# Neighbour-max phase: when the scalar engine collects the second half of each tile's tally, across the working phases and the four drain phases

A Trainium2 kernel in raw Bass, reviewed for correctness before it was run.

## The reference

~~~python
import numpy as np
import jax
import jax.numpy as jnp
def _softmax(x, axis=-1):
    return jax.nn.softmax(x, axis=axis)
def _gelu(x):
    return jax.nn.gelu(x, approximate=True)
def _silu(x):
    return jax.nn.silu(x)
def _sigmoid(x):
    return jax.nn.sigmoid(x)
def _layernorm(x, axis=-1, eps=1e-5):
    m = jnp.mean(x, axis=axis, keepdims=True)
    v = jnp.var(x, axis=axis, keepdims=True)
    return (x - m) / jnp.sqrt(v + eps)
def _scatter_add(tgt, idx, src, axis=0):
    return tgt.at[idx].add(src)
def _segment_sum(src, seg, n):
    return jax.ops.segment_sum(src, seg, n)
kernel_name = 'mk_adj_resnorm_d4_adj_128_d11013'
def setup_inputs(seed: int = 0):
    np.random.seed(seed)
    _w = jnp.asarray
    def _rec_inputs():
        import jax
        import jax.numpy as jnp
        _gk = jax.random.key(seed)
        x = -0.000929 + 1 * jax.random.normal(jax.random.fold_in(_gk, 1), (8192, 128), jnp.float32)
        _a = jax.random.bernoulli(jax.random.fold_in(_gk, 2), 0.00195312, (8192, 8192))
        _a = jnp.logical_or(_a, jnp.swapaxes(_a, -1, -2))
        _a = jnp.logical_or(_a, jnp.eye(8192, dtype=bool))
        adj = _a.astype(jnp.int32)
        return x, adj
    x, adj = _rec_inputs()
    def _L0_gnn_setup():
        import jax
        import jax.numpy as jnp
        import numpy as np
        from jax import lax
        N = 8192
        F = 128
        CHUNK = 64
        key = jax.random.key(seed)
        kx, ka = jax.random.split(key)
        X = jax.random.normal(kx, (N, F), dtype=jnp.float32)
        adj = jax.random.randint(ka, (N, N), 0, 2, dtype=jnp.int32)
        return {'X': X, 'adj': adj}
    _L0_gnn_all = _L0_gnn_setup()
    _L0_gnn_in = {k: v for k, v in _L0_gnn_all.items() if k in ()}
    del _L0_gnn_all
    def _L1_gnn_setup():
        import jax, jax.numpy as jnp
        import numpy as np
        N = 8192
        IN = 128
        OUT = 128
        THR = 0.0001
        ALPHA = 0.2
        NEG = -1000000000.0
        key = jax.random.key(seed)
        k1, k2, k3, k4 = jax.random.split(key, 4)
        inp = jax.random.normal(k1, (N, IN), jnp.float32)
        W = jax.random.normal(k2, (IN, OUT), jnp.float32) * (1.414 * np.sqrt(2.0 / (IN + OUT)))
        a = jax.random.normal(k3, (2 * OUT, 1), jnp.float32) * (1.414 * np.sqrt(2.0 / (2 * OUT + 1)))
        adj = jax.random.randint(k4, (N, N), 0, 2, jnp.int32)
        return {'input': inp, 'W': W, 'a': a, 'adj': adj, 'M': N}
    _L1_gnn_all = _L1_gnn_setup()
    _L1_gnn_in = {k: v for k, v in _L1_gnn_all.items() if k in ('W', 'a', )}
    del _L1_gnn_all
    def _L2_gnn_setup():
        import jax, jax.numpy as jnp
        import numpy as np
        N = 8192
        IN_F = 128
        OUT_F = 128
        ALPHA = 0.2
        NEG_FILL = -9000000000000000.0
        key = jax.random.key(seed)
        k_adj, k_h, k_w, k_a = jax.random.split(key, 4)
        adj = jax.random.randint(k_adj, (N, N), 0, 2, dtype=jnp.int32)
        h = jax.random.normal(k_h, (N, IN_F), dtype=jnp.float32)
        W = jax.random.normal(k_w, (IN_F, OUT_F), dtype=jnp.float32) * (2.0 / (IN_F + OUT_F)) ** 0.5
        a = jax.random.normal(k_a, (2 * OUT_F, 1), dtype=jnp.float32) * (2.0 / (2 * OUT_F + 1)) ** 0.5
        return {'adj': adj, 'h': h, 'W': W, 'a': a}
    _L2_gnn_all = _L2_gnn_setup()
    _L2_gnn_in = {k: v for k, v in _L2_gnn_all.items() if k in ('W', 'a', )}
    del _L2_gnn_all
    def _L3_gnn_setup():
        import jax, jax.numpy as jnp
        import numpy as np
        NEG_INF = -1000000000.0
        key = jax.random.key(seed)
        k1, k2, k3, k4 = jax.random.split(key, 4)
        N, Fin, Fout = (8192, 128, 128)
        h = jax.random.normal(k1, (N, Fin), dtype=jnp.float32)
        adj = jax.random.randint(k2, (N, N), 0, 2, dtype=jnp.int32)
        W = jax.random.normal(k3, (Fin, Fout), dtype=jnp.float32) * (1.0 / np.sqrt(Fin))
        a = jax.random.normal(k4, (2 * Fout,), dtype=jnp.float32) * (1.0 / np.sqrt(2 * Fout))
        return {'h': h, 'adj': adj, 'W': W, 'a': a}
    _L3_gnn_all = _L3_gnn_setup()
    _L3_gnn_in = {k: v for k, v in _L3_gnn_all.items() if k in ('W', 'a', )}
    del _L3_gnn_all
    return {
        "x": x,
        "adj": adj,
        "L1_gnn_W": _L1_gnn_in["W"],
        "L1_gnn_a": _L1_gnn_in["a"],
        "L2_gnn_W": _L2_gnn_in["W"],
        "L2_gnn_a": _L2_gnn_in["a"],
        "L3_gnn_W": _L3_gnn_in["W"],
        "L3_gnn_a": _L3_gnn_in["a"],
    }
def reference(x, adj, L1_gnn_W, L1_gnn_a, L2_gnn_W, L2_gnn_a, L3_gnn_W, L3_gnn_a):
    import jax
    import jax.numpy as jnp
    def _L0_gnn_ref(X, adj):
        import jax
        import jax.numpy as jnp
        import numpy as np
        from jax import lax
        N = 8192
        F = 128
        CHUNK = 64
        neg = jnp.finfo(X.dtype).min
        mask = adj != 0
        n, f = X.shape
        def body(_, mrows):
            vals = jnp.max(jnp.where(mrows[:, :, None], X[None, :, :], neg), axis=1)
            has_nbr = jnp.any(mrows, axis=1)
            return (None, jnp.where(has_nbr[:, None], vals, jnp.zeros((), X.dtype)))
        _, out = lax.scan(body, None, mask.reshape(n // CHUNK, CHUNK, n))
        return out.reshape(n, f)
    def _L1_gnn_ref(input, W, a, adj, M):
        import jax, jax.numpy as jnp
        import numpy as np
        N = 8192
        IN = 128
        OUT = 128
        THR = 0.0001
        ALPHA = 0.2
        NEG = -1000000000.0
        h = input @ W
        a_src = a[:OUT, 0]
        a_dst = a[OUT:, 0]
        e = jax.nn.leaky_relu((h[:M] @ a_src)[:, None] + (h @ a_dst)[None, :], negative_slope=ALPHA)
        valid = (adj[:M] > 0) & (h.sum(axis=1) != 0)[None, :]
        att = jax.nn.softmax(jnp.where(valid, e, NEG), axis=1)
        att = jnp.where(valid, att, 0.0)
        L = valid.sum(axis=1).astype(h.dtype)
        top = att.max(axis=1)
        attention = jnp.where(att >= THR, att, 0.0) * L[:, None]
        attention = jnp.where((top > THR)[:, None], attention, 0.0)
        h_prime = attention @ h
        return jax.nn.elu(h[:M] + h_prime)
    def _L2_gnn_ref(adj, h, W, a):
        import jax, jax.numpy as jnp
        import numpy as np
        N = 8192
        IN_F = 128
        OUT_F = 128
        ALPHA = 0.2
        NEG_FILL = -9000000000000000.0
        Wh = h @ W
        Wh1 = Wh @ a[:OUT_F, :]
        Wh2 = Wh @ a[OUT_F:, :]
        e = jax.nn.leaky_relu(Wh1 + Wh2.T, ALPHA)
        attention = jnp.where(adj > 0, e, jnp.float32(NEG_FILL))
        attention = jax.nn.softmax(attention, axis=1)
        h_prime = attention @ Wh
        return jax.nn.elu(h_prime)
    def _L3_gnn_ref(h, adj, W, a):
        import jax, jax.numpy as jnp
        import numpy as np
        NEG_INF = -1000000000.0
        Fout = W.shape[1]
        Wh = h @ W
        a1, a2 = (a[:Fout], a[Fout:])
        s_key = Wh @ a1
        s_qry = Wh @ a2
        e = jax.nn.leaky_relu(s_qry[:, None] + s_key[None, :], negative_slope=0.2)
        scores = jnp.where(adj > 0, e, jnp.float32(NEG_INF))
        attention = jax.nn.softmax(scores, axis=1)
        h_prime = attention @ Wh
        return jax.nn.elu(h_prime)
    x = _layernorm(x + _L0_gnn_ref(x, adj), axis=-1)
    x = _layernorm(x + _L1_gnn_ref(x, L1_gnn_W, L1_gnn_a, adj, 8192), axis=-1)
    x = _layernorm(x + _L2_gnn_ref(adj, x, L2_gnn_W, L2_gnn_a), axis=-1)
    x = _layernorm(x + _L3_gnn_ref(x, adj, L3_gnn_W, L3_gnn_a), axis=-1)
    return x
_drawn_inputs = setup_inputs
def setup_inputs(seed=0):
    import zlib
    import numpy as np
    out = dict(_drawn_inputs(seed))
    spreads = {}
    factors = {}
    for name, (base, spread) in spreads.items():
        noise = np.random.default_rng([zlib.crc32(name.encode()), seed]).standard_normal(out[name].shape)
        drawn = base * np.exp(spread * noise) if base else spread * noise
        out[name] = jnp.asarray(drawn.astype(out[name].dtype))
    for name, factor in factors.items():
        out[name] = (out[name] * factor).astype(out[name].dtype)
    return out
~~~

## The kernel before

This version deadlocked:

~~~text
DeadlockException: Deadlock detected!
simulate(): machine quiescent with 11 timeline(s) still parked — deadlock:
  core 0 I-20568: parked on DeviceAcquire { device: Engine { engine: PE, component: WAIT_STAGE }, role: OTHER, parts: DeviceParts { mask: 65535, mode: 0 } }
  core 0 I-20568: parked on SemWait { wait: SyncWait { sync_type: semaphore, id: 121, ant_name: Some("lone_made"), wait_mode: sem_ge_imm, wait_value: Some(980), wait_reg: None }, receive_overhead_ns: 29 }
  core 0 I-20570: parked on DeviceAcquire { device: Engine { engine: PE, component: WAIT_STAGE }, role: OTHER, parts: DeviceParts { mask: 65535, mode: 0 } }
  core 0 I-27345: parked on SemWait { wait: SyncWait { sync_type: semaphore, id: 125, ant_name: Some("sums_ready"), wait_mode: sem_ge_imm, wait_value: Some(505), wait_reg: None }, receive_overhead_ns: 7 }
  core 0 I-27347: parked on DeviceAcquire { device: Engine { engine: DVE, component: WAIT_STAGE }, role: OTHER, parts: DeviceParts { mask: 65535, mode: 0 } }
  core 0 I-27349: parked on DeviceAcquire { device: Engine { engine: DVE, component: WAIT_STAGE }, role: OTHER, parts: DeviceParts { mask: 65535, mode: 0 } }
  core 0 I-27351: parked on DeviceAcquire { device: Engine { engine: DVE, component: WAIT_STAGE }, role: OTHER, parts: DeviceParts { mask: 65535, mode: 0 } }
  core 0 I-27353: parked on DeviceAcquire { device: Engine { engine: DVE, component: WAIT_STAGE }, role: OTHER, parts: DeviceParts { mask: 65535, mode: 0 } }
[cut]
~~~

Parts that the change does not touch are left out, as marked.

~~~python
from contextlib import ExitStack
import concourse.bass as bass
from concourse import mybir
F32 = mybir.dt.float32
BF16 = mybir.dt.bfloat16
FP8 = mybir.dt.float8e4
I32 = mybir.dt.int32
U32 = mybir.dt.uint32
U8 = mybir.dt.uint8
U16 = mybir.dt.uint16
ALU = mybir.AluOpType
ACT = mybir.ActivationFunctionType
AXX = mybir.AxisListType.X
P = 128
N = 8192
F = 128
T = N // P
WORD = 16
WPG = P // WORD
COLS = 2 * WPG
NW = N // WORD
EXPONENT = 0x7F800000
MORE = 8
DEEP = 4
SLOTS = 24
SIZES = (12, 3, 2, 2, 5)
GROUPS = len(SIZES)
FIRST = [sum(SIZES[:g]) for g in range(GROUPS)]
SURE = 2
HALF = SLOTS // 2
SRT = (SLOTS + 7) // 8 * 8
CI = 512
NC = N // CI
TC = CI // P
TRB = 8
PIECES = 4
PW = N // PIECES
HT = PW // P // TRB
COUNT_AT = {2: (0, 1), 3: (2,), 4: (3,), 6: (4, 5), 7: (6, 7)}
HALVES = 2
NEED_AT = 2
TOP_AT = 2
PAIRS = T // 2
BIG = 3.0e38
EPS = 1e-5
THR = 1e-4
TINY = 1e-30
QJ = T // 4
SPREAD_AT = 51
THETA_AT = 60
RATIO_AT = 8
CHAIN = 5
WR = 8
AR = 4
AHEAD_AT = 1
LAG = 4
STEEP = 2.0 ** 30
EXPO_AT = 50
XW_AT = 36
# ... lines 60 to 63 left out
SPARE = []
SEMS = []
class Phase:
# ... lines 67 to 71 left out
    def take(self, name):
        self.all.append(self.nc.alloc_semaphore(name=name))
# ... lines 74 to 79 left out
    def __init__(self, eng, sem, base=0):
        self.eng, self.sem, self.base, self.n = eng, sem, base, 0
    def did(self, ins):
        self.n += 1
        ins.then_inc(self.sem, 1)
    def settle(self):
        if self.base + self.n > 0:
            self.eng.wait_ge(self.sem, self.base + self.n)
    def do(self, ins):
        self.did(ins)
        self.settle()
class Tally:
    def __init__(self, eng, sem, start=0):
        self.eng, self.sem, self.n = eng, sem, 0
        self.reg = eng.alloc_register(f"tally_{sem.name}")
        eng.reg_mov(self.reg, start)
    def wait(self, n=1):
        self.eng.reg_add(self.reg, self.reg, n)
        hold(self.eng, self.sem, self.reg)
    def did(self, ins):
        self.n += 1
        ins.then_inc(self.sem, 1)
    def settle(self):
        n, self.n = self.n, 0
        self.wait(n)
    def do(self, ins):
        self.did(ins)
        self.settle()
def neighbour_max(nc, x, adj, mask_t, x_ext, nm, deg, consts):
    ident_b, ident, powers, code_no, firsts, found, due = consts
    with ExitStack() as ctx:
        sb = lambda n, s, d: ctx.enter_context(nc.sbuf_tensor(n, s, d))
        sem = SEMS[0]
        adjb = sb("adjb", [P, PIECES, PW], I32)
        stage = sb("stage", [P, 2, T, CI], FP8)
        lone = sb("lone", [P, 2, 2, CI], FP8)
        top = sb("top", [P, 2, CI], F32)
        merged = sb("merged", [P, CI], F32)
        ring = sb("ring", [P, SLOTS, F], F32)
        xs = sb("xs", [P, 3, T, F], BF16)
        codes = sb("codes", [P, NW], F32)
        extra_words = sb("extra_words", [P, T, COLS - WPG], BF16)
        keys = sb("keys", [P, NW + (DEEP - 1) * MORE], F32)
        many = sb("many", [P, MORE], F32)
        many_no = sb("many_no", [P, MORE], I32)
        many_high = sb("many_high", [P, DEEP - 1, MORE], F32)
        srt = sb("srt", [P, SRT], F32)
        bit = sb("bit", [P, SRT], I32)
        base = sb("base", [P, SRT], I32)
        pad = sb("pad", [P, SRT], F32)
        junk = sb("junk", [P, T], F32)
        idx = sb("idx", [P, 2, SRT], U32)
        need = sb("need", [P, 2, 4], BF16)
        need_i = sb("need_i", [1, 2, 4], I32)
        missed = sb("missed", [P, 1], F32)
        missed_all = sb("missed_all", [P, 1], F32)
        flag = sb("flag", [P, 1], I32)
        ones = sb("ones", [P, 1], BF16)
        tp = [ctx.enter_context(nc.psum_tensor(f"tp{i}", [P, TRB, P], BF16)) for i in range(2)]
        tally = ctx.enter_context(nc.psum_tensor("tally", [P, T // HALVES, COLS], F32))
        first_ps = ctx.enter_context(nc.psum_tensor("first_ps", [P, CI], F32))
        sums = ctx.enter_context(nc.psum_tensor("sums", [P, 2, 2, CI], F32))
        cnt, before = extra_words[:, :, COLS - 1 - WPG], extra_words[:, :, 0:COLS - 1 - WPG]
        need_ps = tp[1][0:1, 0, 0:8].bitcast(F32)
        high = keys[:, 0:NW]
        low_half = adjb[:, :, :].bitcast(BF16).rearrange("p h (n two) -> p h n two", two=2)[:, :, :, 0]
        x_in = sem("x_in")
        x_copied = sem("x_copied")
        split = sem("split")
        low_ready = sem("low_ready")
        low_in = sem("low_in")
        adj_in = [sem(f"adj_in{h}") for h in range(PIECES)]
        transposed = sem("transposed")
        evacuated = sem("evacuated")
        stage_out = [sem("stage_out0"), sem("stage_out1")]
        counted = sem("counted")
        tally_out = sem("tally_out")
        codes_used = sem("codes_used")
        first_made = sem("first_made")
        lone_made = sem("lone_made")
        need_made = sem("need_made")
        need_summed = sem("need_summed")
        need_in = sem("need_in")
        sums_ready = sem("sums_ready")
        sums_used = sem("sums_used")
        top_merged = sem("top_merged")
        dve_step = sem("dve_step")
        side_step = sem("side_step")
        ring_step = sem("ring_step")
        idx_ready = sem("idx_ready")
        upper_free = sem("upper_free")
        lower_free = sem("lower_free")
        rest_free = sem("rest_free")
        gathered = sem("gathered")
        blanked = sem("blanked")
        rest_ready = sem("rest_ready")
        missed_ready = sem("missed_ready")
        missed_shared = sem("missed_shared")
        flag_ready = sem("flag_ready")
        fb_adj = sem("fb_adj")
        fb_adj_used = sem("fb_adj_used")
        fb_x = sem("fb_x")
        fb_step = sem("fb_step")
        nm_done = sem("nm_done")
        def pair_at(quad, n):
            return quad * PAIRS + n + (quad if n >= TOP_AT else max(quad - 1, 0))
        def top_at(quad):
            return (quad + 1) * PAIRS + quad + (TOP_AT if quad < NC - 1 else 0)
        block = ctx.enter_context(nc.Block())
        lim = xs[:, :, :, :].rearrange("p k t f -> p (k t f)").bitcast(F32)[:, 0:N]
        FJ = 32
        xb = stage[:, 0, :, :].rearrange("p a b -> p (a b)").bitcast(F32)[:, 0:FJ * F]
        fb_rows = stage[:, 1, :, :].rearrange("p a b -> p (a b)").bitcast(I32)
        tmp = adjb[:, :, :].rearrange("p h n -> p (h n)").bitcast(F32)[:, 0:FJ * F]
        @block.sync
        def _(sp):
            sp.dma_start(nm[:, :, :], x.rearrange("(t p) f -> p t f", p=P)).then_inc(x_in, 16)
            for h in range(PIECES):
                sp.dma_start(adjb[:, h, :], adj[0:P, h * PW:(h + 1) * PW]).then_inc(adj_in[h], 16)
            with sp.Fori(1, T) as t:
                for h in range(PIECES):
                    hold(sp, transposed, (t - 1) * 8 + (h + 1) * HT)
                    sp.dma_start(adjb[:, h, :], adj[bass.ds(t * P, P), h * PW:(h + 1) * PW]).then_inc(adj_in[h], 16)
            sp.wait_ge(flag_ready, 1)
            more = sp.value_load(flag[0:1, 0:1], min_val=0, max_val=1)
            with sp.If(more != 0):
                with sp.Fori(0, T) as t:
                    hold(sp, fb_adj_used, t + 1)
                    sp.dma_start(fb_rows, adj[bass.ds(t * P, P), :]).then_inc(fb_adj, 16)
                    with sp.Fori(0, N // FJ) as s:
                        hold(sp, fb_step, (t * (N // FJ) + s) * 3 + 1)
                        sp.dma_start(
                            xb, x[bass.ds(s * FJ, FJ), :].rearrange("j f -> (j f)").partition_broadcast(P),
                        ).then_inc(fb_x, 16)
        @block.gpsimd
        def _(pool):
            pool.dma_start(x_ext[0:N, :], x).then_inc(x_copied, 16)
            pool.wait_ge(low_ready, 1)
            pool.dma_start(x_ext[N:N + 1, :], top[0:1, 0, 0:F]).then_inc(low_in, 16)
            pool.wait_ge(x_copied, 16)
            pool.wait_ge(low_in, 16)
            blanks = Tally(pool, blanked, 1)
            extra = Tally(pool, low_in, 16)
            pool.sem_inc(blanked, 1)
            for free in (upper_free, lower_free, rest_free):
                pool.sem_inc(free, 1)
            def gather(k, first, number, done):
                for s in range(first, first + number):
                    pool.indirect_dma_start(ring[:, s, :], None, x_ext,
                                            bass.IndirectOffsetOnAxis(ap=idx[:, k, s:s + 1], axis=0)).then_inc(done, 16)
            def report():
                extra.wait(0)
                blanks.wait(0)
                pool.sem_inc(rest_ready, 1)
            def tile(t, k):
                hold(pool, idx_ready, t + 1)
                hold(pool, upper_free, t + 1)
                gather(k, HALF // 2, HALF // 2, gathered)
                report()
                hold(pool, lower_free, t + 1)
                gather(k, 0, HALF // 2, gathered)
                hold(pool, rest_free, t + 1)
                gather(k, FIRST[1], SIZES[1], low_in)
                pool.reg_add(extra.reg, extra.reg, 16 * SIZES[1])
                hold(pool, need_in, t + 1)
                for g in range(SURE, GROUPS):
                    rows = pool.value_load(need_i[0:1, k, g - SURE:g - SURE + 1], min_val=0, max_val=P)
                    with pool.If(rows != 0):
                        gather(k, FIRST[g], SIZES[g], low_in)
                        pool.reg_add(extra.reg, extra.reg, 16 * SIZES[g])
                    with pool.If(rows == 0):
                        nc.gpsimd.memset(ring[:, FIRST[g]:FIRST[g] + SIZES[g], :], -BIG).then_inc(blanked, 1)
                        pool.reg_add(blanks.reg, blanks.reg, 1)
            with pool.Fori(0, T // 2) as it:
                tile(it * 2, 0)
                tile(it * 2 + 1, 1)
            report()
            pool.wait_ge(missed_ready, 1)
            nc.gpsimd.partition_all_reduce(missed_all[:, :], missed[:, :], P, bass.bass_isa.ReduceOp.max).then_inc(missed_shared, 1)
        @block.scalar
        def _(act):
            act.sem_inc(evacuated, 2)
            for q in range(2):
                act.sem_inc(stage_out[q], 16)
            def lone_half(p, a):
                act.wait_ge(first_made, 2 * p + a + 1)
                nc.scalar.activation(lone[:, p % 2, a, :], first_ps[:, :], ACT.Relu, saturate=False).then_inc(lone_made, 1)
            def take_tally(t, h):
                act.wait_ge(counted, HALVES * t + h + 1)
                if t > 0:
                    act.wait_ge(codes_used, t)
                g = T // HALVES
                words = codes[:, :].rearrange("p (g w) -> p g w", w=WPG)
                nc.scalar.activation(words[:, h * g:(h + 1) * g, :], tally[:, :, 0:WPG], ACT.Copy).then_inc(tally_out, 1)
                nc.scalar.activation(extra_words[:, h * g:(h + 1) * g, :], tally[:, :, WPG:COLS], ACT.Copy).then_inc(tally_out, 1)
            def phase(t, q, k, turn=True, needs=True, pairs=None, quad=None):
                for e in range(8):
                    paired = pairs is not None and e + 1 in pairs[1]
                    if paired:
                        lone_half(pairs[0] + e + 1, 0)
                    if e == 0 and t > 0:
                        take_tally(t - 1, 1)
                    if turn:
                        if k == 0 and e == 0:
                            hold(act, stage_out[q], (quad + 1) * 16)
                        hold(act, transposed, t * 8 + e + 1)
                        nc.scalar.activation(stage[:, q, e * TRB:(e + 1) * TRB, k * P:(k + 1) * P],
                                             tp[e % 2][:, :, :].bitcast(U16), ACT.Sign, saturate=False).then_inc(evacuated, 1)
                    if paired:
                        lone_half(pairs[0] + e + 1, 1)
                    if e == NEED_AT and needs:
                        hold(act, need_summed, t - 1)
                        nc.scalar.activation(need_i[0:1, k % 2, :], need_ps, ACT.Copy).then_inc(need_in, 1)
                    if e == 5 and turn:
                        take_tally(t, 0)
                if turn and k == TC - 1:
                    hold(act, evacuated, 2 + (t + 1) * 8)
                    act.dma_start(mask_t[bass.ds(quad_of(quad, q), 1), :, :].rearrange("c p n -> p (c n)"),
                                  stage[:, q, :, :].rearrange("p a b -> p (a b)").bitcast(U8)).then_inc(stage_out[q], 16)
            def quad_of(it, q):
                return it * 2 + q
            for k in range(TC):
                phase(k, 0, k, needs=k >= 2, pairs=(-8, {8}) if k == TC - 1 else None, quad=0)
            for k in range(TC):
                phase(TC + k, 1, k, pairs=(8 * k, set(range(1, 9))), quad=0)
            for it in range(1, NC // 2):
                for q in range(2):
                    for k in range(TC):
                        phase((it * 2 + q) * TC + k, q, k, pairs=((it * 2 + q - 1) * 32 + 8 * k, set(range(1, 9))), quad=it)
            for k in range(TC):
                phase(T + k, 0, k, turn=False, needs=k < 2, pairs=((NC - 1) * 32 + 8 * k, set(range(1, 9 if k < TC - 1 else 8))))
            for q in range(2):
                act.wait_ge(stage_out[q], (NC // 2 + 1) * 16)
        @block.tensor
        def _(pe):
            pe.wait_ge(split, 5)
            def turn(t, e):
                if e % HT == 0:
                    hold(pe, adj_in[e // HT], (t + 1) * 16)
                pe.wait_ge(evacuated, t * 8 + e + 1)
                for i in range(TRB):
                    j = (e * TRB + i) * P
                    last = nc.tensor.transpose(tp[e % 2][:, i, :], low_half[:, j // PW, j % PW:j % PW + P], ident_b[:, :])
                last.then_inc(transposed, 1)
            def rows_in_need(s, k, turned):
                hold(pe, evacuated, turned)
                hold(pe, need_made, s + 1)
                nc.tensor.matmul(need_ps, ones[:, :], need[:, k % 2, :], start=True, stop=True).then_inc(need_summed, 1)
            def count(q, k, e):
                for g in range(e * TRB, (e + 1) * TRB):
                    last = nc.tensor.matmul(tally[:, g % (T // HALVES), :], stage[:, q, g, k * P:(k + 1) * P], powers[:, :], start=True, stop=True)
                return last
            def first_half(p, q, n, a):
                if 2 * p + a > 0:
                    pe.wait_ge(lone_made, 2 * p + a)
                nc.tensor.matmul(first_ps[:, :], firsts[:, :], stage[:, q, 2 * n + a, :], start=True, stop=True).then_inc(first_made, 1)
            def sum_half(quad, n, a):
                p, at = quad * PAIRS + n, pair_at(quad, n)
                pe.wait_ge(lone_made, 2 * p + a + 1)
                if a == 0:
                    pe.wait_ge(sums_used, at + 1)
                for part_ in range(3):
                    last = nc.tensor.matmul(sums[:, at % 2, a, :], xs[:, part_, 2 * n + a, :], lone[:, p % 2, a, :], start=(part_ == 0), stop=(part_ == 2))
                if a == 1:
                    last.then_inc(sums_ready, 1)
            def turn_top(quad):
                at = top_at(quad)
                pe.wait_ge(top_merged, quad + 1)
                pe.wait_ge(sums_used, at + 1)
                for k in range(TC):
                    last = nc.tensor.transpose(sums[:, at % 2, 0, k * P:(k + 1) * P], merged[:, k * P:(k + 1) * P], ident[:, :])
                last.then_inc(sums_ready, 1)
            def phase(t, q, k, turns=True, needs=True, quad=None, tops=True):
                for e in range(8):
                    n = 8 * k + e
                    p = None if quad is None else quad * PAIRS + n
                    ahead = None
                    if quad is not None and n + 1 < PAIRS:
                        ahead = (p + 1, 1 - q, n + 1)
                    elif quad is not None and turns:
                        ahead = (p + 1, q, 0)
                    if ahead is not None:
                        first_half(*ahead, 0)
                    if turns:
                        if e == NEED_AT + 1 and needs:
                            hold(pe, need_in, t - 1)
                        turn(t, e)
                    if quad is not None:
                        sum_half(quad, n, 0)
                    if ahead is not None:
                        first_half(*ahead, 1)
                    if e == NEED_AT and needs:
                        rows_in_need(t - 2, k, t * 8 + NEED_AT + 2 if turns else T * 8 + 2)
                    if quad is None and k == TC - 1 and e == 7:
                        hold(pe, evacuated, t * 8 + 3)
                        for a in range(2):
                            first_half(0, q, 0, a)
                    if turns and e in COUNT_AT:
                        if e == 2 and t > 0:
                            pe.wait_ge(tally_out, 2 * HALVES * t)
                        if e == 6:
                            pe.wait_ge(tally_out, 2 * HALVES * t + 2)
                        hold(pe, evacuated, t * 8 + COUNT_AT[e][-1] + 1 + 2)
                        for block_ in COUNT_AT[e]:
                            last = count(q, k, block_)
                        if e in (4, 7):
                            last.then_inc(counted, 1)
                    if quad is not None:
                        sum_half(quad, n, 1)
                        if n == TOP_AT - 1 and tops:
                            turn_top(quad - 1)
            for k in range(TC):
                phase(k, 0, k, needs=k >= 2)
            for k in range(TC):
                phase(TC + k, 1, k, quad=0, tops=False)
            for it in range(1, NC // 2):
                for q in range(2):
                    for k in range(TC):
                        phase((it * 2 + q) * TC + k, q, k, quad=it * 2 + q - 1)
            for k in range(TC):
                phase(T + k, 0, k, turns=False, needs=k < 2, quad=NC - 1)
            turn_top(NC - 1)
        @block.vector
        def _(dve):
            dve.sem_inc(sums_used, 2)
            steps = Steps(dve, dve_step)
            side = Steps(dve, side_step)
            tree = Steps(dve, ring_step)
            nc.vector.memset(top[0:1, 0, 0:F], -BIG).then_inc(low_ready, 1)
            steps.do(nc.vector.memset(ones[:, :], 1.0))
            steps.do(nc.vector.memset(need[:, :, :], 0.0))
            dve.wait_ge(x_in, 16)
            for k in range(3):
                nc.vector.tensor_copy(xs[:, k, :, :], nm[:, :, :]).then_inc(split, 1)
                dve.wait_ge(split, 2 * k + 1)
                if k < 2:
                    nc.vector.tensor_tensor(out=nm[:, :, :], in0=nm[:, :, :], in1=xs[:, k, :, :], op=ALU.subtract).then_inc(split, 1)
                    dve.wait_ge(split, 2 * k + 2)
            dve.wait_ge(low_in, 16)
            def pair(quad, n):
                at = pair_at(quad, n)
                dve.wait_ge(sums_ready, at + 1)
                if n == 0:
                    nc.vector.tensor_copy(top[:, :, :], sums[:, at % 2, :, :]).then_inc(sums_used, 1)
                else:
                    nc.vector.tensor_tensor(out=top[:, :, :], in0=top[:, :, :], in1=sums[:, at % 2, :, :], op=ALU.max).then_inc(sums_used, 1)
            def larger(to, first, second, number):
                tree.settle()
                return nc.vector.tensor_tensor(out=ring[:, to:to + number, :], in0=ring[:, first:first + number, :],
                                               in1=ring[:, second:second + number, :], op=ALU.max)
            def into(s, first, second):
                tree.settle()
                one = lambda i: nm[:, bass.ds(s, 1), :] if i is None else ring[:, i:i + 1, :]
                return nc.vector.tensor_tensor(out=nm[:, bass.ds(s, 1), :], in0=one(first), in1=one(second), op=ALU.max)
            def merge(quad):
                dve.wait_ge(sums_used, 2 + pair_at(quad, PAIRS - 1) + 1)
                nc.vector.tensor_tensor(out=merged[:, :], in0=top[:, 0, :], in1=top[:, 1, :], op=ALU.max).then_inc(top_merged, 1)
            def take_top(quad):
                at = top_at(quad)
                dve.wait_ge(sums_ready, at + 1)
                tiles = nm[:, bass.ds(quad * TC, TC), :].rearrange("p k f -> p (k f)")
                nc.vector.tensor_tensor(out=tiles, in0=tiles, in1=sums[:, at % 2, 0, :], op=ALU.max).then_inc(sums_used, 1)
            def phase(t, k, extracts=True, finishes=True, quad=None, tops=True):
                s = t - 1
                old = t - 3
                h = HALF
                tops = tops and quad is not None and k == 0
                def bits(ap):
                    return ap.bitcast(I32)
                def step(e):
                    if quad is not None:
                        pair(quad, 8 * k + e)
                        if tops and e == TOP_AT - 1:
                            take_top(quad - 1)
                x, y = codes[:, :], many[:, :]
                by_group = lambda ap: ap.rearrange("p (g w) -> p g w", w=WPG)
                if tops:
                    merge(quad - 1)
                if finishes:
                    hold(dve, gathered, (old + 1) * 16 * SIZES[0])
                    larger(0, 0, h // 2, h // 2).then_inc(upper_free, 1)
                if tops:
                    hold(dve, top_merged, quad)
                step(0)
                if extracts:
                    dve.wait_ge(tally_out, 2 * HALVES * (s + 1))
                    steps.did(nc.vector.tensor_scalar(bits(high), bits(x), EXPONENT, None, ALU.bitwise_and))
                    side.did(nc.vector.tensor_scalar(junk[:, :], cnt, -1.0, 0.0, ALU.add, ALU.max))
                    side.did(nc.vector.tensor_reduce(deg[:, bass.ds(s, 1)], cnt, axis=AXX, op=ALU.add))
                if finishes:
                    hold(dve, upper_free, old + 2)
                    tree.did(larger(0, 0, h // 4, h // 4))
                if extracts:
                    steps.settle()
                    steps.did(nc.vector.scalar_tensor_tensor(out=by_group(high)[:, :, 1:WPG], in0=before, scalar=0.0, in1=by_group(high)[:, :, 1:WPG],
                                                             op0=ALU.is_equal, op1=ALU.mult))
                if finishes:
                    tree.did(larger(0, 0, 1, 1))
                if extracts:
                    side.settle()
                    side.did(nc.vector.tensor_reduce(due[:, bass.ds(s, 1)], junk[:, :], axis=AXX, op=ALU.add))
# ... lines 481 to 510 left out
                for d in range(DEEP - 1):
# ... lines 512 to 514 left out
                    if d == 0:
                        step(4)
                    if finishes and d == 1:
                        tree.did(larger(h, h, h + 1, 1))
                    if finishes and d == 2:
                        tree.did(larger(h, h, h + 2, 1))
                    if extracts:
# ... lines 522 to 605 left out
def first_norm(nc, x, X, deg, has, stats):
    with ExitStack() as ctx:
        sem = SEMS[0]
        bn = ctx.enter_context(nc.sbuf_tensor("bn0", [P, T, 6], F32))
        xin = ctx.enter_context(nc.sbuf_tensor("xin", [P, T, F], F32))
# ... lines 611 to 635 left out
def attention_layer(nc, layer, W, a_src, a_dst, mask_t, X, has, stats, rstd, ident, lastrow, nhd, dest):
    cut = layer == 1
    with ExitStack() as ctx:
        sb = lambda n, s, d: ctx.enter_context(nc.sbuf_tensor(f"{n}_{layer}", s, d))
# ... lines 640 to 643 left out
        XT = sb("XT", [P, N], F32)
        GX = sb("GX", [P, T, F], F32)
        Wn = sb("Wn", [P, F], F32)
        WT = sb("WT", [P, F], F32)
# ... lines 648 to 653 left out
        D = sb("D", [P, 2], F32)
        nb = sb("nb", [P, 3], F32)
        E = sb("E", [P, T], F32)
        G = sb("G", [P, T], F32)
# ... lines 658 to 671 left out
        banks = [ctx.enter_context(nc.psum_tensor(f"bank{i}_{layer}", [P, 512], F32)) for i in range(8)]
        with ExitStack() as pctx:
            psem = lambda n: SEMS[0](f"{n}_{layer}")
            if cut:
                B = pctx.enter_context(nc.sbuf_tensor("B_1", [P, T], F32))
                low = pctx.enter_context(nc.sbuf_tensor("low_1", [P, 1], F32))
                rest = pctx.enter_context(nc.sbuf_tensor("rest_1", [P, T], F32))
# ... lines 679 to 685 left out
            NG = T // 4
# ... lines 687 to 855 left out
        PO = CI // 2
# ... lines 857 to 916 left out
        def _(pe):
            def row_terms(c):
                if cut and (not isinstance(c, int) or c > 0):
                    hold(pe, th_done, c)
                nc.tensor.matmul(row_bank[:, :], Urep[:, :], XT[:, bass.ds(c * CI, CI)], start=True, stop=True).then_inc(z_ps, 1)
# ... lines 922 to 965 left out
            def ahead_of(c, b, state, scores):
                while state[0] < scores or (scores == T and state[1] < T):
                    if state[0] < T:
                        lifted_scores(c, b, state[0])
# ... lines 970 to 986 left out
            def chunk(c, b, first, last_chunk=False):
                if first:
                    row_terms(0)
                    if cut:
# ... lines 991 to 993 left out
                        turn_limits(0)
                if cut and not last_chunk:
                    turn_parts(c + 1)
                    row_terms(c + 1)
                state = [0, 0]
                for j in range(T):
                    if j == (24 if cut else 8) and not first:
                        if cut:
                            hold(pe, den_taken, c + 1)
                            if not last_chunk:
                                hold(pe, parts_made, c + 2)
                        post(c - 1, 1 - b)
                    if j == 32 and not last_chunk and not cut:
                        row_terms(c + 1)
                    if cut and not last_chunk:
                        ahead_of(c + 1, 1 - b, state, min(T, max(0, (j - AHEAD_AT) * 2 // 3 * 2)))
                        if j == SPREAD_AT:
# ... lines 1011 to 1022 left out
        def _(act):
# ... lines 1024 to 1050 left out
            def limits(c, b, expo_of=None):
                for j in range(T):
                    if j == XW_AT and expo_of is not None:
                        take_xw(expo_of)
                    if j == EXPO_AT and expo_of is not None:
                        expo(expo_of)
                    above_free.wait()
# ... lines 1058 to 1098 left out
        def _(dve):
# ... lines 1100 to 1157 left out
            def chunk(c, b, first, last_chunk=False):
                q = qb[:, b, :]
                hold(dve, q_ready, c + 1)
                if cut:
# ... lines 1162 to 1168 left out
                    for j in range(T):
# ... lines 1170 to 1175 left out
                        nc.vector.scalar_tensor_tensor(out=w[:, j % WR, :], in0=q, scalar=E[:, j:j + 1], in1=u[:, j % 4, :],
                                                       op0=ALU.max, op1=ALU.mult).then_inc(w_made, 1)
                        if j == 36 and not first:
                            post(c - 1, 1 - b)
                        if j == 48 and not first:
                            post_rest(c - 1, 1 - b)
                else:
                    for j in range(T):
# ... lines 1184 to 1186 left out
                        nc.vector.scalar_tensor_tensor(out=w[:, j % WR, :], in0=q, scalar=E[:, j:j + 1], in1=m[:, b, j, :],
                                                       op0=ALU.max, op1=ALU.mult).then_inc(w_made, 1)
                        if j == 24 and not first:
                            post(c - 1, 1 - b)
                        if j == 28 and not first:
                            post_rest(c - 1, 1 - b)
                hold(dve, w_made, (c + 1) * T)
# ... lines 1194 to 1200 left out
def program(nc, x, adj, W1, a1, W2, a2, W3, a3, out):
    mask_t = nc.dram_tensor("mask_t", [NC, P, T * CI], U8, kind="Internal").ap()
    x_ext = nc.dram_tensor("x_ext", [N + 1, F], F32, kind="Internal").ap()
    nhd = nc.dram_tensor("nhd", [1, N], F32, kind="Internal").ap()
    with ExitStack() as ctx:
        SPARE[:] = [ctx.enter_context(nc.semaphore("spare"))]
        sb = lambda n, s, d: ctx.enter_context(nc.sbuf_tensor(n, s, d))
        X = sb("X", [P, T, F], F32)
# ... lines 1209 to 1215 left out
        with Phase(nc), ExitStack() as c0:
            sb0 = lambda n, s, d: c0.enter_context(nc.sbuf_tensor(n, s, d))
# ... lines 1218 to 1221 left out
            with ExitStack() as c1:
                power_i = c1.enter_context(nc.sbuf_tensor("power_i", [P, WPG], I32))
                earlier = c1.enter_context(nc.sbuf_tensor("earlier", [P, WPG - 1], F32))
                firsts_f = c1.enter_context(nc.sbuf_tensor("firsts_f", [P, WPG, WORD], F32))
# ... lines 1226 to 1270 left out
        with Phase(nc), ExitStack() as c2:
            nohas = c2.enter_context(nc.sbuf_tensor("nohas", [P, T], F32))
            nhT = c2.enter_context(nc.sbuf_tensor("nhT", [T, P], F32))
            tps = c2.enter_context(nc.psum_tensor("tps", [T, P], F32))
# ... lines 1275 to 1316 left out
_INS = ["x", "adj", "L1_gnn_W", "L1_gnn_a", "L2_gnn_W", "L2_gnn_a", "L3_gnn_W", "L3_gnn_a"]
def kernel(**inputs):
# ... lines 1319 to 1323 left out
    for name in _INS:
# ... lines 1325 to 1328 left out
        args.append(nc.dram_tensor(f"in_{name}", a.shape, mybir.dt.from_np(a.dtype), kind="ExternalInput").ap())
    out = nc.dram_tensor("out", (N, F), F32, kind="ExternalOutput").ap()
# ... lines 1331 to 1334 left out
~~~

## The change

The scalar engine copies each tile's tally bank out in two halves: the first during the tile's own phase, the second at the start of the following phase. The condition on that second copy now covers phases 1 to T, so each of the 64 tiles is collected exactly once. The remaining drain phases finish the pairs of the last quad. This is meant to remove the deadlock in which the kernel stopped near the end of the neighbour maximum.

~~~diff
--- before.py
+++ after.py
@@ -276,9 +276,9 @@
                 for e in range(8):
                     paired = pairs is not None and e + 1 in pairs[1]
                     if paired:
                         lone_half(pairs[0] + e + 1, 0)
-                    if e == 0 and t > 0:
+                    if e == 0 and 0 < t <= T:
                         take_tally(t - 1, 1)
                     if turn:
                         if k == 0 and e == 0:
                             hold(act, stage_out[q], (quad + 1) * 16)
~~~

## The check

The check is the build for the chip, then a run in the instruction-level simulator with its race detector on. The run must end, and the outputs must be finite and agree with the reference within bounds. The ways it can end:

A. it passes
B. a data race: two accesses to the same memory (SBUF, PSUM or DRAM) that nothing orders, a PSUM bank conflict among them
C. a semaphore race: a wait that different increments can meet, or an increment or clear that is not ordered with a wait and can change what the wait sees
D. deadlock or hang: instructions wait on each other for ever, whether the build finds the cycle, the simulator stops, or the run times out
E. NaN or inf turns up in an output or on the way
F. wrong values: finite, but they differ from the reference by more than the check allows
G. a read of memory that was never written or still holds another tile's data, or an access out of bounds
H. the build refuses the kernel: no space, an operand or instruction that the hardware rules do not allow, or a check of the builder such as low-precision accumulation
I. the chip stops the program with an error

## The review, before the run

**The old deadlock.** The drain loop calls `phase(T + k, 0, k, turn=False, ...)` for k = 0..3.
- Under `t > 0`, phase 65 called `take_tally(64, 1)`, which waits for `counted` >= 2·64+2 = 130. PE increments `counted` twice per turning phase, so it ends at 128.
- ACT had just run `lone_half(489, 0)`, leaving `lone_made` at 979.
- PE then waits in `first_half(490, 0)` for 980, which is the reported value.
- DVE waits for pair n=9 of quad 15: `pair_at` = 480+9+15 = 504, so 505, also as reported.

One cause explains both waits.

**Tally counts after the change.**
- `take_tally(t, 0)` runs for t = 0..63, and `take_tally(t-1, 1)` for t = 1..64.
- Every half is therefore taken once, and `tally_out` ends at 4·64 = 256.
- DVE's largest shown wait is `2 * HALVES * (s + 1)` = 256 at s = 63.
- PE's largest are 4·63 = 252 at e=2 and 254 at e=6.
- At phase 64 ACT needs `counted` >= 128, given by e=7 of phase 63, and `codes_used` >= 63. Both are reachable, and the old run passed this point.

**Tally bank.** The Trainium skill's PSUM page says a write by one engine and a read by another in one bank and quadrant must not overlap. PE's e=2..4 counts wait for both previous copies. Its e=6..7 counts wait for the current first half. ACT reads only after `counted`. Safe.

**`codes` and `extra_words`.** Half 0 waits for `codes_used` >= t. Half 1 waits for t-1, already met when that tile's half 0 was taken. The increment of `codes_used` is in omitted code, but the old run cycled through it for the earlier tiles.

**Drain pairs.**
- `lone_half` covers p = 0 once, then 1..511; the last phase uses 1..7, giving 505..511. `lone_made` reaches 1024.
- PE's last `sum_half` needs 2·511+2 = 1024.
- At n=31 with no turns `ahead` is None, so there is no extra `first_half`. The 1024 `first_made` increments match ACT's waits.

**Sums banks.** `top_at(15)` = 527 follows `pair_at(15, 31)` = 526. The `sums_used` wait of at+1 with two initial credits gives a two-slot ring. Safe.

**Need row.**
- `rows_in_need` runs for s = 62 and 63 in phases 64 and 65, and ACT copies both because `needs=k < 2`. `need_in` reaches 64, which Pool's last tile requires.
- The `need_in` hold sits inside `if turns`, so it is skipped here. In phase 65 PE overwrites `need_ps`, which ACT read in phase 64.
- Before that write PE has passed `lone_made` >= 978 or later. Those increments come from ACT instructions after the phase-64 read, so the write is ordered. No transposes use `tp[1]` any more, and `evacuated` >= 514 is met.

**Stage buffers.** ACT overwrites a half only after `counted` has covered the counts, `first_made` the first-half matmuls, and `stage_out[q]` the mask DMA. The final waits of 144 equal 16 + 8·16.

**Pool and the ring.** Tile 63 needs `upper_free` >= 64, which DVE gives when it starts finishing tile 62 in phase 65. The report for tile 62 comes before the `need_in` wait of tile 63, so no cycle closes. The final `report()` covers tile 63.

**Numerics and shapes.** No operand changes. Counts up to 128 are exact in the BF16 `extra_words`. The three-way BF16 split of x keeps nearly fp32 accuracy in the sums.

**Least trusted place.** The end of the DVE program, with the last merge and transposed top, and everything after the neighbour maximum are least certain. Much of that code is omitted, and the failed run never reached it. The implicit order on `need_ps` in the drain comes next.

Chances: A 0.76, B 0.06, C 0.03, D 0.06, E 0.01, F 0.05, G 0.02, H 0.005, I 0.005.

Forecast: A.

## The result

The version failed with a data race.

~~~text
RaceCondition: Single-core race (core 0)
READ(top) without proper synchronization with prior op WRITE(top) which is DVE instruction #3271, but this READ is only synchronized with DVE instructions through #3270.
Prior Instruction I-27333 : DVE TensorTensor wait:S[sums_ready]>=505 out=[dt.float32@top_set:[[1024, 128], [1, 1024]]] in=[dt.float32@top_set:[[1024, 128], [1, 1024]], dt.float32@sums_set:[[2048, 128], [1, 1024]]] op=AluOpType.max  update:S[sums_used]++1
Current Instruction I-27337 : DVE TensorTensor wait:S[sums_ready]>=506 out=[dt.float32@top_set:[[1024, 128], [1, 1024]]] in=[dt.float32@top_set:[[1024, 128], [1, 1024]], dt.float32@sums_set+1024:[[2048, 128], [1, 1024]]] op=AluOpType.max  update:S[sums_used]++1
~~~

## The repair

A later version passed the same check. Against the failing version:

~~~diff
--- before.py
+++ after.py
@@ -416,18 +416,19 @@
                     nc.vector.tensor_tensor(out=nm[:, :, :], in0=nm[:, :, :], in1=xs[:, k, :, :], op=ALU.subtract).then_inc(split, 1)
                     dve.wait_ge(split, 2 * k + 2)
             dve.wait_ge(low_in, 16)
             def pair(quad, n):
                 at = pair_at(quad, n)
                 dve.wait_ge(sums_ready, at + 1)
                 if n == 0:
                     nc.vector.tensor_copy(top[:, :, :], sums[:, at % 2, :, :]).then_inc(sums_used, 1)
                 else:
+                    dve.wait_ge(sums_used, 2 + pair_at(quad, n - 1) + 1)
                     nc.vector.tensor_tensor(out=top[:, :, :], in0=top[:, :, :], in1=sums[:, at % 2, :, :], op=ALU.max).then_inc(sums_used, 1)
             def larger(to, first, second, number):
                 tree.settle()
                 return nc.vector.tensor_tensor(out=ring[:, to:to + number, :], in0=ring[:, first:first + number, :],
                                                in1=ring[:, second:second + number, :], op=ALU.max)
             def into(s, first, second):
                 tree.settle()
                 one = lambda i: nm[:, bass.ds(s, 1), :] if i is None else ring[:, i:i + 1, :]
                 return nc.vector.tensor_tensor(out=nm[:, bass.ds(s, 1), :], in0=one(first), in1=one(second), op=ALU.max)
~~~

## Why

**The fault.** `pair` updates `top` in place: for n > 0 it reads `top[:, :, :]`, takes the max with a bank of `sums` and writes `top[:, :, :]`. Its only wait is `dve.wait_ge(sums_ready, at + 1)`. That semaphore comes from PE and says the sums bank is filled. It does not say that the previous `pair` on DVE has finished writing `top`.

**The two instructions.** The prior one waits for 505, so at = 504. With quad 15 and n >= `TOP_AT`, `pair_at` is 480 + n + 15, so n = 9. The current one waits for 506, so n = 10. Since n = 8·k + e, these are e = 1 and e = 2 of k = 1, which is drain phase 65.

**What the wait does imply.** Before PE fills bank 505 it runs `pe.wait_ge(sums_used, at + 1)`, that is 506. DVE gives two credits at the start, so 506 needs 504 updates, at = 0 to 503. Through PE, pair 10 therefore knows that pair 8 (at = 503) is complete. Pair 9 is at = 504, one too late. By itself this two-slot ring orders an update against those two or more before it, not against the one directly before. The message agrees that pair 9's write is not covered: it is DVE instruction #3271, and the read is synchronized only through #3270. If `finishes` holds in phase 65, tree operations stand between pairs 8 and 9, so #3270 is not pair 8 and some other wait reaches it; the lines that would show which are omitted.

**Why it appeared here.** The same run went through at = 0 to 504 without a report, so other waits covered the gap until then. The shown part of DVE's `phase` has such waits: `steps.settle()` and `side.settle()` under `if extracts:`, and the `tree.settle()` inside `larger` under `if finishes:`. Between pair 8 and pair 9, for example, the settle before `larger(0, 0, 1, 1)` waits for a tree operation issued after pair 8. In phase 65, s = t − 1 = 64 lies past the last tile, so the `extracts` work and its settles are presumably gone. The calls that set `extracts` and the lines that place `step(1)` and `step(2)` are omitted, so that explanation is inferred.

**The change under review did not create this.** It removed the tally waits that ACT could never meet. The older version stopped with DVE parked on `sums_ready` >= 505, which is pair 9 itself, so pair 10 never executed there. Ending the deadlock let the run reach the first uncovered pair.

**The repair.** Its one line, in the `else` branch, is `dve.wait_ge(sums_used, 2 + pair_at(quad, n - 1) + 1)`. For n = 10 it is 2 + 504 + 1 = 507. The two credits plus updates at = 0 to 504 make exactly 507, and the last of these fires when pair 9 completes.

At n = 2 of a later quad, `take_top` holds the slot between pairs 1 and 2. The wait still names pair 1, which is the last writer of `top`. For n = 0 the branch is a `tensor_copy`; for later quads it follows `hold(dve, top_merged, quad)`, so it needs no new line.

This is a cure: the read now waits for the completion of the write it depends on. The later version passed the check with this single line.

**Not settled.** The message does not say what stands between the two instructions, nor whether other drain pairs would also have been reported. The new wait covers every n > 0.

## On a chip

Harm is possible but not shown: the Trainium skill's page "VectorE: DVE Perf Modes" reports that a same-engine read after a write without a semaphore can see stale data, notably in the writer's last columns, and a stale `top` would lose a maximum. The same page says one intervening DVE instruction removes the effect, and whether one stands between these two pairs is not shown; nor are its measured cases, a per-partition statistic read as a scalar operand and a copy of a tile's tail, the same as a full-width update in place.

## The review in hindsight

The review's fault was an omission beside this step: "The `sums_used` wait of at+1 with two initial credits gives a two-slot ring. Safe." That is right for the `sums` banks, but `top`, which the same instruction reads and writes, was never listed as a buffer. Nothing was said about what orders one pair after another on the same engine.

The shown code raises the question. `merge` waits for `2 + pair_at(quad, PAIRS - 1) + 1` before it reads `top`, and `hold(dve, top_merged, quad)` guards the next overwrite. `pair` has no such line. Setting the two credits against at+1 gives "pair before last" as the newest update known complete.

Whether another wait filled the gap in each phase depended on omitted lines, so where the race would fire could not be read off. But `if extracts:` around the visible settles, with s = 64 in phase 65, marked the drain as the place to doubt.

The account of the old deadlock and the tally counts were right. The review also warned that code beyond the old stop was unproven; it looked to the last merge and beyond, while the report came at pair 10, the next `pair` after the one on which the old run was parked.

## What to carry to other kernels

For an accumulator updated in place on one engine other than PE, find the wait or explicit drain that shows the directly preceding update complete. A credit ring of two slots through another engine by itself proves nothing later than the update two before.

Where that wait is borrowed from neighbouring work, check the drain phases in which that work is switched off. After a deadlock is removed, treat the first instructions past the old stopping point as never checked.
